# A change to a kernel

A Trainium2 kernel in raw Bass. Each change is traced through the code before it is run; then its result is given, and at the end why.

## The inputs

From the reference program:

~~~python
kernel_name = 'mk_adj_ffn_d2_adj_r2_1c24be'
~~~

The reference program's inputs, by name, type and shape:

~~~text
x: float32 [4096, 128]
adj: float32 [4096, 4096]
L0_gnn_W_in1: float32 [128, 256]
L0_gnn_b_in1: float32 [256]
L0_gnn_W_out1: float32 [256, 256]
L0_gnn_b_out1: float32 [256]
L0_gnn_W_self1: float32 [128, 256]
L0_gnn_b_self1: float32 [256]
L0_gnn_g1: float32 [256]
L0_gnn_be1: float32 [256]
L0_gnn_W_in2: float32 [256, 128]
L0_gnn_b_in2: float32 [128]
L0_gnn_W_out2: float32 [128, 128]
L0_gnn_b_out2: float32 [128]
L0_gnn_W_self2: float32 [256, 128]
L0_gnn_b_self2: float32 [128]
L0_gnn_g2: float32 [128]
L0_gnn_be2: float32 [128]
L0_ffn_gate_w: float32 [128, 8]
L0_ffn_gate_b: float32 [8]
L0_ffn_w1: float32 [8, 128, 512]
L0_ffn_b1: float32 [8, 512]
L0_ffn_w2: float32 [8, 512, 128]
L0_ffn_b2: float32 [8, 128]
L1_gnn_W: float32 [128]
L1_ffn_route_id: int32 [64]
L1_ffn_Wi: float32 [256, 128]
L1_ffn_bi: float32 [256]
L1_ffn_Wr: float32 [2, 16, 256, 256]
L1_ffn_br: float32 [2, 16, 256]
L1_ffn_Ws: float32 [2, 1, 256, 256]
L1_ffn_bs: float32 [2, 1, 256]
L1_ffn_Wo: float32 [128, 256]
L1_ffn_bo: float32 [128]
~~~

## The kernel

This version passes the check below. Parts that the changes do not touch are left out, as marked.

~~~python
from contextlib import ExitStack
import concourse.bass as bass
from concourse import mybir
F32 = mybir.dt.float32
BF16 = mybir.dt.bfloat16
I8 = mybir.dt.int8
I32 = mybir.dt.int32
U32 = mybir.dt.uint32
ALU = mybir.AluOpType
ACT = mybir.ActivationFunctionType
AX = mybir.AxisListType
ds = bass.ds
P = 128
N = 4096
D = 128
DH = 256
NT = N // P
BT = 4
BW = BT * P
NB = N // BW
HT = NT // 2
HALF = HT * BW
# ... lines 23 to 38 left out
E2 = 16
SEG = N // 64
SB = BW // SEG
KH = DH // P
L2 = 2
SH = SB // 2
NG = L2 * SB // SH
# ... lines 46 to 57 left out
CW = 2048
NC = HALF // CW
def build(nc, A, out):
    ctx = ExitStack()
    with ctx:
# ... lines 63 to 72 left out
        ring = [[sb(f"ring{s}{h}", [P, HALF]) for h in range(2)] for s in range(2)]
        S = sb("S", [P, NT * D])
        U = sb("U", [P, NT * D])
        R = sb("R", [P, NT * D])
        ident = sb("ident", [P, P])
# ... lines 78 to 80 left out
        W = sb("W", [P, 2 * DH + KH * 2 * D])
# ... lines 82 to 146 left out
        e_lim, e_sub = [R[:, CAP * (2 + i):CAP * (3 + i)] for i in range(2)]
        e_odd = R[:, CAP * 4:CAP * 5].bitcast(I32)
        e_tags = [R[:, CAP * 5 + 2 * CT * i:CAP * 5 + 2 * CT * (i + 1)].rearrange("p (t c) -> p t c", t=CT, c=2) for i in range(2)]
# ... lines 150 to 155 left out
        b_i = part(at, KH)
        b_r = part(at + KH, L2 * KH * E2)
        at += KH + L2 * KH * E2
        b_s = part(at, L2 * KH)
        w_g = part(at + L2 * KH, 1)
        at += L2 * KH + 1
        route_sb = part(at, N // SEG)[0:1].bitcast(I32)
        assert at + N // SEG <= WORK
        F2_INPUTS = [(w_i, "WiT"), (w_o, "WoT"), (b_o, "bo_bc"), (b_i, "bi"), (b_r, "br"), (b_s, "bs"),
                     (w_g, "gnn_W"), (route_sb[:, :], "route")]
        oT, x3_even, hn3, hT3, ob = [part(BW * i, BW) for i in range(5)]
        x3_odd = part(at + N // SEG, BW)
        assert at + N // SEG + BW <= WORK
        def x3_of(k):
            return (x3_even, x3_odd)[k % 2]
        h_b = part(5 * BW, KH * BW)
        h_a = U[:, 0:KH * BW]
        wst = [ring[0][1][:, KH * DH * i:KH * DH * (i + 1)] for i in range(L2 * SB)]
        SLICE = 4
        NS = L2 * E2 // SLICE
        def slice_of(i):
            l, c = i // (NS // L2), i % (NS // L2)
            return ring[0][l][:, c * SLICE * KH * DH:(c + 1) * SLICE * KH * DH].rearrange("p (e n) -> p e n", e=SLICE, n=KH * DH)
# ... lines 179 to 181 left out
        QP = NQ // 4
        SW = BW // 2
        tf = [ring[0][0][:, NQ * HC * i:NQ * HC * (i + 1)] for i in range(4)]
        T1, T2, T3, T4n = [v.rearrange("p (q c) -> p q c", q=NQ, c=HC) for v in tf]
        def form_buffer(v):
            return v.rearrange("p (q c) -> p q c", q=QP, c=SW)
        at = 4 * NQ * HC
        S1 = [form_buffer(ring[0][0][:, at + QP * SW * i:at + QP * SW * (i + 1)]) for i in range(2)]
        at += 2 * QP * SW
        S2 = [form_buffer(ring[0][0][:, at + QP * SW * i:at + QP * SW * (i + 1)]) for i in range(2)]
        at = KH * BW + 2 * BW
        S4 = [form_buffer(U[:, at + QP * SW * i:at + QP * SW * (i + 1)]) for i in range(2)]
        Eh = W[:, 0:SW]
        Fh = W[:, SW:2 * SW]
        sel_all = W[:, 2 * SW:2 * SW + P]
        sel_low = W[:, 2 * SW + P:2 * SW + 2 * P]
        def parts(qq):
            v = ring[1][qq // 2][:, qq % 2 * QUART:(qq % 2 + 1) * QUART].rearrange("p (q j i c) -> p q j i c", q=QP, j=2, i=2, c=SW)
# ... lines 200 to 202 left out
        SPLIT = range(1, NB)
        def quarters_done(b, qq):
            return 3 + (b - 1) * 4 + qq + 1
        def group_rows(g, m):
            at = m * BW + g * SH % SB * SEG
            return (h_b, h_a)[g * SH // SB][:, at:at + SH * SEG]
        HW = BW // 2
        H2 = BT // 2
        def turned(k, g, pair, m):
# ... lines 212 to 218 stand in the diff
        rstd3, nm3, ve3 = [e_rows[0][:, NT * i:NT * (i + 1)] for i in range(2, 5)]
        def tiles(ap, n=BT, w=D):
            return ap.rearrange("p (t d) -> p t d", t=n, d=w)
        sel = R[:, BW:BW + 1]
        identb = R[:, BW + 4:BW + 4 + P // 2].bitcast(BF16)
        empties = R[:, BW + 128:BW + 128 + BW // 2].bitcast(BF16)
        fill = U[:, 0:10 * ROW]
        t_at = 1536
        t_in1T = R[:, t_at:t_at + 256]
        t_out1 = R[:, t_at + 256:t_at + 768]
        t_in2T = R[:, t_at + 768:t_at + 1024]
        t_out2 = R[:, t_at + 1024:t_at + 1152]
        t_bin2 = R[:, t_at + 1152:t_at + 1280]
        t_bs2 = R[:, t_at + 1280:t_at + 1408]
        t_s1 = R[:, t_at + 1408:t_at + 1664]
        t_bin1 = R[:, t_at + 1664:t_at + 1664 + KH]
        t_b1 = R[0:2, t_at - 256:t_at]
        t_in1d = R[:, t_at - 512:t_at - 256]
        minus = R[:, t_at - 640:t_at - 512]
        at_last = R[0:2, t_at - 768:t_at - 640]
        WEIGHTS = ((R[:, t_at:t_at + 1664 + KH], "first_weights"), (t_b1, "first_biases"), (b_us[:, D:2 * D], "b_out2_bc"),
# ... lines 240 to 247 left out
        PA = [pb(f"PA{i}", [P, BW]) for i in range(2)]
        SR = pb("SR", [P, BW])
        SM = pb("SM", [P, BW])
        T = [pb(f"T{i}", [P, BW]) for i in range(2)]
        O = [pb(f"O{i}", [P, BW]) for i in range(2)]
        HB = [PA[0], PA[1], SR, SM]
        LB = [SR, SM, O[0], O[1]]
        YB = [O[0], O[1], T[0]]
# ... lines 256 to 342 left out
        s_cross = sem("s_cross")
        s_e = sem("s_e")
# ... lines 345 to 348 left out
        s_x3 = sem("s_x3")
# ... lines 350 to 353 left out
        s_hT3 = sem("s_hT3")
# ... lines 355 to 359 left out
        s_wg = [sem(f"s_wg{g}") for g in range(NG)]
        s_wu = sem("s_wu")
        s_l = sem("s_l")
# ... lines 363 to 365 left out
        s_rc = sem("s_rc")
        s_rt = sem("s_rt")
        s_last = [sem(f"s_last{h}") for h in range(2)]
        s_fin = sem("s_fin")
        s_x3b = sem("s_x3b")
        s_out = sem("s_out")
        s_stored = sem("s_stored")
        s_fin2 = sem("s_fin2")
        def load_quarter(eng, M, b, slot, q):
            at = q % 2 * QUART
            eng.dma_start(ring[slot][q // 2][:, at:at + QUART],
                          M[ds(b, 1), :, q * QUART:(q + 1) * QUART].rearrange("o p n -> (o p) n")).then_inc(s_ring[slot][q], 16)
# ... lines 378 to 388 left out
        def alone(eng):
            eng.sem_inc(ticks[eng], 1)
# ... lines 391 to 401 left out
        def _(sp):
# ... lines 403 to 405 left out
            def load_eighth(n):
                wide = QUART // 2
                done = s_ring[slot_of(0)][n // 2] if n % 2 else s_half[n // 2]
                sp.dma_start(ring[slot_of(0)][n // 4][:, n % 4 * wide:(n % 4 + 1) * wide],
                             adjc[ds(blk(0), 1), :, n * wide:(n + 1) * wide].rearrange("o p n -> (o p) n")).then_inc(done, 16)
# ... lines 411 to 416 left out
            for dst, name in WEIGHTS:
                sp.dma_start(dst, A[name]).then_inc(s_wts, 16)
# ... lines 419 to 442 left out
            def block_inputs(j, slot):
                sp.wait_ge(s_clean2, j - 1)
                alone(sp)
                sp.dma_start(thr2[slot][:, :], thr_d[ds(j, 1), :].to_broadcast([P, BW])).then_inc(s_thr2[slot], 16)
            def load_xb(j):
                sp.wait_ge(s_x1, j + 1)
                alone(sp)
                sp.dma_start(tiles(xb), x_t[:, ds(j * BT, BT), :]).then_inc(s_xb, 16)
# ... lines 451 to 480 left out
            def load_weights(e, par):
                sp.dma_start(e_w1[par], A["w1"][ds(e, 1)].rearrange("o p f -> (o p) f")).then_inc(s_ein[par], 16)
                sp.dma_start(e_w2[par], A["w2"][ds(e, 1)].rearrange("o p f -> (o p) f")).then_inc(s_ein[par], 16)
                sp.dma_start(e_b1[par], A["b1"][ds(e, 1)].rearrange("o p f -> (o p) f")).then_inc(s_ein[par], 16)
                sp.dma_start(e_b2[par], A["b2_bc"][ds(e, 1)].rearrange("o p f -> (o p) f")).then_inc(s_ein[par], 16)
# ... lines 486 to 488 left out
            for n, q in enumerate(ORDER2):
# ... lines 490 to 494 left out
                sp.dma_start(ring[0][q // 2][:, at:at + QUART], A["Wr"][q // 2, :, at:at + QUART]).then_inc(s_ring[0][q], 16)
            sp.wait_ge(s_sc, 16 * NT)
            def load_rows(e, par):
                sp.dma_start(tiles(e_rows[par], CT, ROW), disp_t[:, ds(e * CT, CT), :]).then_inc(s_rin[par], 16)
# ... lines 499 to 501 left out
            for dst, name in F2_INPUTS:
                sp.dma_start(dst, A[name]).then_inc(s_wts3, 16)
# ... lines 504 to 517 left out
            for c, (lo, hi) in enumerate(CHUNKS):
                sp.dma_start(tiles(R[:, lo * D:hi * D], hi - lo), y_t[:, lo:hi, :]).then_inc(s_yin[c], 16)
            def load_group(k, g):
                if k > 1:
                    sp.wait_ge(s_wu, (k - 2) * (L2 * SB) + (g + 1) * SH)
                    alone(sp)
                for n in range(g * SH, (g + 1) * SH):
                    l, s = n // SB, n % SB
                    e = sp.value_load(route_sb[0:1, ds((k - 1) * SB + s, 1)], min_val=0, max_val=E2 - 1)
                    sp.dma_start(wst[n], w_d[ds(e + l * E2, 1)].rearrange("o p n -> (o p) n")).then_inc(s_wg[g], 16)
            def refill3(b, q):
                if b - 1 in SPLIT:
                    sp.wait_ge(s_quart3, quarters_done(b - 1, q))
                elif q < 3:
                    sp.wait_ge(s_quart3, q + 1)
                else:
                    sp.wait_ge(s_agg3, 1)
                alone(sp)
                load_quarter(sp, adjT, b, 1, q)
            sp.wait_ge(s_wts3, 16 * len(F2_INPUTS))
            sp.wait_ge(s_wkept, 16 * NS)
            refill3(1, 0)
            refill3(1, 1)
            load_group(1, 0)
# ... lines 542 to 558 stand in the diff
            alone(sp)
            store_half(sp, 0)
            sp.wait_ge(s_stored, 16 * (NB - 1))
            for h in range(2):
                sp.wait_ge(s_last[h], 16)
        @block.scalar
        def _(act):
            def check(k, q):
# ... lines 567 to 574 left out
                for col in range(q * NC // 2, (q + 1) * NC // 2):
                    src = ring[slot][col // NC][:, col % NC * CW:(col % NC + 1) * CW]
                    act.drain()
                    last = nc.scalar.activation(junk, src, ACT.Gelu, scale=GELU_SCALE, accum_out=csum[slot][:, col:col + 1])
                if q == 3:
                    last.then_inc(s_cnt, 1)
            def evac_hT(k):
                act.wait_ge(s_hTp, k + 1)
                nc.scalar.copy(hT[k % 2], T[0][:, :]).then_inc(s_hT, 1)
            def normalise(k):
                act.wait_ge(s_rstd, k + 1)
                alone(act)
                for t in range(BT):
                    zt = z1[:, t * DH:(t + 1) * DH]
                    last = nc.scalar.activation(zt, zt, ACT.Identity, bias=nm[:, t:t + 1], scale=rstd[:, t:t + 1])
                last.then_inc(s_z, 1)
            def relu_h1(k):
# ... lines 592 to 594 left out
                for f in range(KH):
                    last = nc.scalar.activation(h1T[:, f * BW:(f + 1) * BW], T[f][:, :], ACT.Relu,
                                                bias=gb1[:, KH + f:KH + f + 1], scale=gb1[:, f:f + 1])
# ... lines 598 to 612 left out
            def step2(k, slot, rnd, prev, nxt):
# ... lines 614 to 617 left out
                nc.scalar.copy(p2T, PA[1 - slot][:, :]).then_inc(s_p2, 1)
                act.wait_ge(s_hn2p, k)
                nc.scalar.copy(hnT, T[1][:, :]).then_inc(s_hn2T, 1)
                if k == NB:
                    act.wait_ge(s_shift, 1)
                    for t in range(BT):
                        at = (NB - 1) * BW + t * D
                        last = nc.scalar.activation(rows[:, t * ROW:t * ROW + D], S[:, at:at + D], ACT.Identity,
                                                    bias=placed[:, BT + t:BT + t + 1], scale=rstd[:, t:t + 1])
# ... lines 627 to 630 left out
            def expert(e, par):
                act.wait_ge(s_xTp, e + 1)
                nc.scalar.copy(e_xT[:, 0:BW], T[0][:, :])
                nc.scalar.copy(e_xT[:, BW:CAP], T[1][:, 0:CAP - BW]).then_inc(s_xT, 1)
                act.wait_ge(s_ein[par], (e // 2 + 1) * 64)
                if e == E1 - 1:
                    for n, (lo, hi) in enumerate(LPARTS):
                        for f in range(FK):
                            q = n * FK + f
                            act.wait_ge(s_h1, e * (2 * FK) + q + 1)
                            nc.scalar.activation(e_hm[:, f * CAP + lo * P:f * CAP + hi * P], HB[q % 4][:, 0:(hi - lo) * P],
                                                 ACT.Relu, bias=e_b1[par][:, f:f + 1]).then_inc(s_hm, 1)
                    return
                for q in range(2 * FK):
                    f, c = q // 2, q % 2
                    act.wait_ge(s_h1, e * (2 * FK) + q + 1)
                    nc.scalar.activation(e_hm[:, f * CAP + c * CAP // 2:f * CAP + (c + 1) * CAP // 2], HB[q % 4][:, 0:CAP // 2],
                                         ACT.Relu, bias=e_b1[par][:, f:f + 1]).then_inc(s_hm, 1)
# ... lines 649 to 652 left out
            for c, (lo, hi) in enumerate(CHUNKS):
                if c >= FIRST:
                    act.wait_ge(s_rstd3, c + 1)
                    alone(act)
                    for t in range(lo, hi):
                        last = nc.scalar.activation(S[:, t * D:(t + 1) * D], R[:, t * D:(t + 1) * D], ACT.Identity,
                                                    bias=nm3[:, t:t + 1], scale=rstd3[:, t:t + 1])
                    last.then_inc(s_hid2, 1)
            def last_inputs():
                for h in range(2):
                    act.wait_ge(s_hn3p, NB + h)
                    nc.scalar.copy(hT3[:, h * HW:(h + 1) * HW], T[h][:, h * HW:(h + 1) * HW]).then_inc(s_hT3, 1)
                for h in range(2):
                    act.wait_ge(s_h0p, NB + h)
                    for m in range(KH):
                        last = nc.scalar.activation(h_last[:, m * BW + h * HW:m * BW + (h + 1) * HW], O[h][:, m * HW:(m + 1) * HW],
                                                    ACT.Relu, bias=b_i[:, m:m + 1])
                    last.then_inc(s_h0, 1)
                for g in range(NG):
                    act.wait_ge(s_la, g + 1)
                    alone(act)
                    rows = group_rows(g, 0)
                    nc.scalar.activation(rows, rows, ACT.Relu).then_inc(s_l, 1)
            def scaled_sum(k):
# ... lines 677 to 682 stand in the diff
                        e = act.value_load(route_sb[0:1, ds((NB - 1) * SB + s, 1)], min_val=0, max_val=E2 - 1)
                        last = nc.scalar.copy(b_last[:, :, s:s + 1], b_r.rearrange("p (lm e) -> p lm e", lm=L2 * KH, e=E2)[:, :, ds(e, 1)])
                    last.then_inc(s_bl, 1)
                    return
                if k == NB:
                    last_inputs()
# ... lines 689 to 718 stand in the diff
            store_half(act, 1)
        @block.gpsimd
        def _(pool):
            nc.gpsimd.memset(ident[:, :], 0.0)
            nc.gpsimd.memset(onesb[:, :], 1.0)
            nc.gpsimd.memset(ones[:, :], 1.0)
            nc.gpsimd.memset(neg_half[:, 0:8], -0.5)
            pool.drain()
            nc.gpsimd.affine_select(out=ident[:, :], in_=ident[:, :], compare_op=ALU.not_equal, fill=1.0, base=0,
# ... lines 728 to 731 left out
            def inv_sqrt(n, var, s_in, at_in, s_out, nth, ve=ve, rstd=rstd):
# ... lines 733 to 737 left out
                nc.gpsimd.tensor_tensor(rstd[:, 0:n], ve[:, 0:n], neg_half[:, 0:1].to_broadcast([P, n]), ALU.pow).then_inc(s_out, 1)
# ... lines 739 to 745 left out
            nc.gpsimd.affine_select(out=minus, in_=ident[:, :], compare_op=ALU.not_equal, fill=-1.0, base=-LAST,
                                    pattern=[[0, P]], channel_multiplier=1)
            pool.drain()
            nc.gpsimd.tensor_copy(identb, ident[:, :])
# ... lines 750 to 764 left out
            def own_T2(k):
# ... lines 766 to 770 left out
                nc.gpsimd.tensor_tensor(R[:, at], R[:, at], own, ALU.add).then_inc(s_own, 1)
# ... lines 772 to 817 left out
            def store_rows(k):
                pool.wait_ge(s_out, k + 1)
                alone(pool)
                nc.gpsimd.dma_start(out_t[:, ds((k - 1) * BT, BT), :], tiles(ob)).then_inc(s_stored, 16)
            def add_bias(k, normed):
                pool.wait_ge(s_hn3, normed)
                alone(pool)
                nc.gpsimd.tensor_tensor(tiles(x3_of(k)), tiles(x3_of(k)), b_o.unsqueeze(1).to_broadcast([P, BT, D]), ALU.add).then_inc(s_x3b, 1)
# ... lines 826 to 834 stand in the diff
            store_rows(NB - 1)
            add_bias(NB, NB + 1)
        @block.vector
        def _(dve):
            mv8 = tiles(mv[:, :], 8, 2)
            def stats(tile_of, n, first=0):
# ... lines 841 to 875 left out
            def mask_block(slot, th, tmp):
                for h in range(2):
                    with dve.Fori(0, HT) as t:
                        piece = ring[slot][h][:, ds(t * BW, BW)]
# ... lines 880 to 883 left out
            def verdict(k):
                dve.wait_ge(s_sums, k + 1)
                alone(dve)
                nc.vector.tensor_copy(ms, SM[:, 0:BT])
                nc.vector.tensor_scalar(sumc, SM[:, 0:BT], EPS, None, ALU.add)
                nc.vector.tensor_scalar(nn, SM[:, 0:BT], 0.0, None, ALU.is_le)
# ... lines 890 to 971 left out
            def self_rows(k):
                for u in range(2):
# ... lines 974 to 976 left out
                    nc.vector.tensor_copy(z1[:, some], O[u][:, :]).then_inc(s_zpre, 1)
# ... lines 978 to 991 left out
            def layer2_inputs(k):
                dve.drain()
                for u in range(2):
                    dve.wait_ge(s_u2, k * 2 + u + 1)
                    alone(dve)
                    src = O[u].rearrange("p (t c) -> p t c", t=2, c=2 * D)
# ... lines 998 to 1004 left out
            def aggregate(k):
                dve.wait_ge(s_agg, k + 1)
                alone(dve)
                nc.vector.tensor_copy(aT, PA[k % 2][:, :]).then_inc(s_raw, 1)
# ... lines 1009 to 1014 left out
            def fold_weights():
# ... lines 1016 to 1027 left out
                nc.vector.tensor_copy(b_us[:, 0:D], O[1][:, 2 * D:3 * D]).then_inc(s_wready, 1)
# ... lines 1029 to 1189 left out
            nc.vector.memset(small[:, 8:12], 0.0).then_inc(s_out, 1)
# ... lines 1191 to 1302 left out
            def raw_rows(k, g):
                dve.wait_ge(s_wu, (k - 1) * (L2 * SB) + (g + 1) * SH)
                alone(dve)
                if g >= 2:
                    dve.wait_ge(s_rt, (k - 1) * NG + g - 1)
                    alone(dve)
                nc.vector.tensor_copy(raw[g % 2], LB[g][:, :]).then_inc(s_rc, 1)
            def relu_rows(k, g):
                l, s = g * SH // SB, g * SH % SB
                dve.wait_ge(s_rt, (k - 1) * NG + g + 1)
                alone(dve)
                for m in range(KH):
                    src = (T, PA)[g % 2][m][:, 0:SH * SEG]
                    bias = b_last[:, l * KH + m, s:s + SH].unsqueeze(2).to_broadcast([P, SH, SEG])
# ... lines 1317 to 1322 left out
            def last_hn3():
                x3 = x3_of(NB)
                dve.wait_ge(s_agg3, NB)
                alone(dve)
                for h in range(2):
                    at = slice(h * HW, (h + 1) * HW)
                    nc.vector.tensor_scalar(oT[:, at], PA[1][:, at], w_g[:, 0:1], None, ALU.mult).then_inc(s_oT, 1)
                for h in range(2):
# ... lines 1331 to 1333 left out
                    nc.vector.tensor_tensor(x3[:, at], O[h][:, at], R[:, ds((NB - 1) * BW + h * HW, HW)], ALU.add)
                    dve.drain()
                    stats(lambda t: x3[:, t * D:(t + 1) * D], (h + 1) * H2, h * H2).then_inc(s_mv4, 1)
                for h in range(2):
                    dve.wait_ge(s_rstd4, NB + h)
                    alone(dve)
                    for t in range(h * H2, (h + 1) * H2):
                        c = slice(t * D, (t + 1) * D)
                        last = nc.vector.tensor_scalar(hn3[:, c], x3[:, c], mv8[:, t, 0:1], rstd[:, t:t + 1], ALU.subtract, ALU.mult)
                    last.then_inc(s_hn3, 1)
                out_rows3(NB - 1)
                dve.wait_ge(s_bl, 1)
                alone(dve)
                for l in range(L2):
                    for g in (2 * l, 2 * l + 1):
                        raw_rows(NB, g)
                    for g in (2 * l, 2 * l + 1):
                        relu_rows(NB, g)
            def row_forms():
                nc.vector.tensor_tensor(sel_all[:, 0:HC], ident[:, 0:HC], ident[:, HC:P], ALU.add)
                nc.vector.tensor_tensor(sel_all[:, HC:P], ident[:, 0:HC], ident[:, HC:P], ALU.add)
                nc.vector.tensor_copy(sel_low[:, 0:HC], ident[:, 0:HC])
                nc.vector.tensor_tensor(sel_low[:, HC:P], ident[:, 0:HC], ident[:, HC:P], ALU.add)
# ... lines 1357 to 1388 left out
            def add_cross(b):
                dve.wait_ge(s_e, b)
                alone(dve)
                nc.vector.tensor_tensor(Fh, PA[0][:, SW:BW], Eh, ALU.add).then_inc(s_f, 1)
                dve.drain()
            def add_outer(b):
                dve.wait_ge(s_quart3, quarters_done(b, 3))
                alone(dve)
                nc.vector.tensor_tensor(Eh[HC:P, :], PA[1][HC:P, SW:BW], Eh[HC:P, :], ALU.add).then_inc(s_ef, 1)
            def aggregate_rows(k):
# ... lines 1399 to 1405 stand in the diff
                x3 = x3_of(k)
                dve.wait_ge(s_rstd4, k)
                alone(dve)
                for t in range(BT):
                    c = slice(t * D, (t + 1) * D)
                    last = nc.vector.tensor_scalar(hn3[:, c], x3[:, c], mv8[:, t, 0:1], rstd[:, t:t + 1], ALU.subtract, ALU.mult)
                last.then_inc(s_hn3, 1)
            def out_rows3(k):
                dve.wait_ge(s_x3b, k)
                alone(dve)
                if k > 1:
                    dve.wait_ge(s_stored, (k - 1) * 16)
                    alone(dve)
                dve.wait_ge(s_fin, k)
# ... lines 1420 to 1425 stand in the diff
                sum_forms(k, 1)
                cross_forms(k, 1)
# ... lines 1428 to 1456 stand in the diff
            second_forms(1, 0)
            third_forms(1, 0)
            for k in SPLIT:
                split_step(k)
            add_outer(NB - 1)
            last_hn3()
# ... lines 1463 to 1466 left out
            for h in range(2):
                at = slice(h * BW // 2, (h + 1) * BW // 2)
                dve.wait_ge(s_fin, NB + h)
                alone(dve)
                nc.vector.tensor_tensor(ob[:, at], T[h][:, at], x3_of(NB)[:, at], ALU.add).then_inc(s_out, 1)
            dve.drain()
        @block.tensor
        def _(pe):
            def weight_products():
# ... lines 1476 to 1479 left out
                for kk in range(KH):
                    nc.tensor.matmul(O[0][:, 0:DH], t_in1d[:, kk * P:(kk + 1) * P], t_out1[:, kk * DH:(kk + 1) * DH], start=kk == 0, stop=kk == KH - 1)
                for kk in range(KH):
                    nc.tensor.matmul(O[1][:, kk * D:(kk + 1) * D], t_in2T[:, kk * P:(kk + 1) * P], t_out2, start=True, stop=True)
                nc.tensor.matmul(O[1][:, 2 * D:3 * D], t_bin2, t_out2, start=True, stop=True).then_inc(s_wprod, 1)
            def keep_warm(n, moving, bank):
                for _ in range(n):
                    nc.tensor.matmul(bank[:, :], ident[:, :], moving, start=True, stop=True)
            def column_sums(k):
                pe.wait_ge(s_raw, k + 1)
                for t in range(BT):
                    last = nc.tensor.matmul(SM[:, t:t + 1], aT[:, t * P:(t + 1) * P], sel[:, 0:1], start=True, stop=True)
# ... lines 1492 to 1495 left out
            def sum_verdict(k):
                pe.wait_ge(s_bad, k + 1)
                nc.tensor.matmul(SM[0:1, 2 * BT:2 * BT + 1], bad, ones[:, 0:1], start=True, stop=True).then_inc(s_flag, 1)
            def products(X, slot, lo, hi, s_quarter, order=range(NT), bank=None):
                out_T = PA[slot if bank is None else bank]
                for n in range(lo, hi):
                    t = order[n]
                    mm = nc.tensor.matmul(out_T[:, :], X[:, t * D:(t + 1) * D], ring[slot][t // HT][:, (t % HT) * BW:(t % HT + 1) * BW],
# ... lines 1504 to 1507 left out
            def products1(k, lo, hi):
                slot = slot_of(k)
                for t in range(lo, hi):
# ... lines 1511 to 1520 left out
                    mm = nc.tensor.matmul(PA[k % 2][:, :], S[:, t * D:(t + 1) * D], ring[slot][t // HT][:, (t % HT) * BW:(t % HT + 1) * BW],
# ... lines 1522 to 1532 left out
            def out_rows(k):
                pe.wait_ge(s_aT, k + 1)
                for t in range(BT):
                    if t % 2 == 0:
                        pe.wait_ge(s_zpre, k * 2 + t // 2 + 1)
                    nc.tensor.matmul(O[t // 2][:, t % 2 * DH:(t % 2 + 1) * DH], aT[:, t * P:(t + 1) * P], W_io, start=True, stop=True).then_inc(s_o1, 1)
# ... lines 1539 to 1598 left out
            def tail_d(k):
# ... lines 1600 to 1603 left out
                nc.tensor.matmul(SM[:, BT * E1:2 * BT * E1], onesb[:, :], oh, start=True, stop=True).then_inc(s_cum, 1)
# ... lines 1605 to 1724 left out
            def first_pairs(k, qq, lo=0, hi=QP):
                c = (k - 1) * 4 + qq
                q11 = parts(qq)[0]
                pe.wait_ge(s_form, 4 * c + 3)
                for q in range(lo, hi):
                    pair(PA[0], slice(0, SW), B11[:, qq * QP + q, :], q11[:, q, :], T2[:, qq * QP + q, :], S2[c % 2][:, q, :],
                         start=qq == 0 and q == 0)
            def cross_pairs(k, qq):
                c = (k - 1) * 4 + qq
                s3 = parts(qq)[2]
                pe.wait_ge(s_form, 4 * c + 2)
                for q in range(0, QP, 2):
                    mm = pair(PA[0], slice(SW, BW), T3[:, qq * QP + q, :], s3[:, q, :], T3[:, qq * QP + q + 1, :], s3[:, q + 1, :])
                if qq == 3:
                    mm.then_inc(s_cross, 1)
            def right_pairs(k, qq, lo=0, hi=QP):
                c = (k - 1) * 4 + qq
                q22 = parts(qq)[3]
                if qq == 0:
                    pe.wait_ge(s_oT, k + 2)
                pe.wait_ge(s_form, 4 * c + 1)
                for q in range(lo, hi):
                    pair(PA[1], slice(SW, BW), T4n[:, qq * QP + q, :], q22[:, q, :], T1[:, qq * QP + q, :], S1[c % 2][:, q, :],
                         start=qq == 0 and q == 0)
            def left_pairs(k, qq, lo=0, hi=QP):
                c = (k - 1) * 4 + qq
                q12 = parts(qq)[1]
                pe.wait_ge(s_form, 4 * c + 4)
                for q in range(lo, hi):
                    mm = pair(PA[1], slice(0, SW), B21[:, qq * QP + q, :], q12[:, q, :], B22[:, qq * QP + q, :], S4[c % 2][:, q, :])
                if hi == QP:
                    mm.then_inc(s_quart3, 1)
            def select(b):
                pe.wait_ge(s_ef, b)
                for h in range(2):
                    some = slice(h * HC, (h + 1) * HC)
                    nc.tensor.matmul(PA[1][some, SW:BW], sel_all[:, some], Fh, start=False, stop=True, skip_group_check=True)
                for h in range(2):
                    some = slice(h * HC, (h + 1) * HC)
                    mm = nc.tensor.matmul(PA[1][some, 0:SW], sel_low[:, some], Eh, start=False, stop=True, skip_group_check=True)
                mm.then_inc(s_agg3, 1)
            def turn_sum_half(h):
                pe.wait_ge(s_oT, NB + 2 + h)
                for t in range(h * H2, (h + 1) * H2):
                    last = nc.tensor.transpose(O[h][:, t * P:(t + 1) * P], oT[:, t * P:(t + 1) * P], ident[:, :])
                last.then_inc(s_oTt, 1)
            def turn_hn3_half(h):
                pe.wait_ge(s_hn3, NB + h)
                pe.wait_ge(s_l, (NB - 1) * NG - 1 + h)
                for t in range(h * H2, (h + 1) * H2):
                    last = nc.tensor.transpose(T[h][:, t * P:(t + 1) * P], hn3[:, t * P:(t + 1) * P], ident[:, :])
                last.then_inc(s_hn3p, 1)
            def h0_half(h):
                pe.wait_ge(s_hT3, NB + h)
                for m in range(KH):
                    last = nc.tensor.matmul(O[h][:, m * HW:(m + 1) * HW], w_i[:, m * P:(m + 1) * P], hT3[:, h * HW:(h + 1) * HW], start=True, stop=True)
                last.then_inc(s_h0p, 1)
# ... lines 1782 to 1795 stand in the diff
                for m in range(KH):
                    for h in range(2):
                        at = m * P + h * HC
                        last = nc.tensor.matmul(O[m][h * HC:(h + 1) * HC, :], w_i[:, at:at + HC], hT3, start=True, stop=True)
# ... lines 1800 to 1809 stand in the diff
                    pe.wait_ge(s_l, (k - 1) * NG + g - SB // SH + 1)
                    if k == NB:
                        pe.wait_ge(s_lv, g - SB // SH + 1)
                pe.wait_ge(s_wg[g], 16 * SH * k)
                for pair in range(SH // 2):
                    s0 = half * SH + 2 * pair
                    n0 = l * SB + s0
                    for kk in range(KH):
                        for c in range(2):
                            s = s0 + c
                            mm = nc.tensor.matmul(LB[g][c * SEG:(c + 1) * SEG, pair * DH:(pair + 1) * DH],
                                                  src[:, kk * BW + s * SEG:kk * BW + (s + 1) * SEG],
                                                  wst[n0 + c][:, kk * DH:(kk + 1) * DH], start=kk == 0, stop=kk == KH - 1)
                            if kk == KH - 1:
# ... lines 1824 to 1829 stand in the diff
            def out_proj(k):
                if k < NB:
                    pe.wait_ge(s_l, k * NG)
                for t in range(BT):
                    if k == NB and t % 2 == 0:
                        pe.wait_ge(s_l, (k - 1) * NG + 3 + t // 2)
                        pe.wait_ge(s_lv, 3 + t // 2)
                    for kk in range(KH):
                        for h in range(2):
                            at = kk * BW + t * P + h * HC
                            mm = nc.tensor.matmul((T[t // 2] if k == NB else PA[0] if k == NB - 1 else SR)[h * HC:(h + 1) * HC, t * D:(t + 1) * D], h_a[:, at:at + HC],
                                                  w_o[:, kk * D:(kk + 1) * D], start=kk == 0, stop=kk == KH - 1)
                    if t == BT - 1 or k == NB and t == 1:
                        mm.then_inc(s_fin, 1)
# ... lines 1844 to 1849 stand in the diff
                    pe.wait_ge(s_f, k - 1)
                first_pairs(k, 0)
                if k > 1:
                    select(k - 1)
                cross_pairs(k, 0)
# ... lines 1855 to 1886 stand in the diff
                turn_sum_half(1)
                keep_warm(3, S[:, 0:BW], PA[1])
                turn_hn3_half(0)
                keep_warm(1, S[:, 0:BW], PA[1])
                turn_hn3_half(1)
                h0_half(0)
                h0_half(1)
                out_proj(NB - 1)
                layer(k, 0)
                turn_routed(k, 0)
                turn_routed(k, 1)
                layer(k, 1)
                turn_routed(k, 2)
                turn_routed(k, 3)
                out_proj(k)
            pe.wait_ge(s_oT, 1)
            products3(0, 1, 0, NT).then_inc(s_agg3, 1)
            for k in SPLIT:
                split_block(k)
            last3(NB)
def kernel(**inputs):
# ... lines 1908 to 1918 left out
    def rep(v):
        return _np.broadcast_to(v.reshape(-1, P).T[:, :, None], (P, v.size // P, P)).reshape(P, -1)
    L = {
        "x": g["x"],
        "adj_cols": cols(g["adj"]),
        "adjT_cols": cols(g["adj"].T),
        "x_cols": g["x"].reshape(NT, P, D).transpose(1, 0, 2).reshape(P, NT * D),
        "first_weights": _np.concatenate([
            by_part(_np.ascontiguousarray(g["L0_gnn_W_in1"].T)).reshape(P, -1), by_part(g["L0_gnn_W_out1"]).reshape(P, -1),
            g["L0_gnn_W_in2"].T, g["L0_gnn_W_out2"], rep(g["L0_gnn_b_in2"]), bc(g["L0_gnn_b_self2"]), g["L0_gnn_W_self1"],
            g["L0_gnn_b_in1"].reshape(KH, P).T], axis=1),
# ... lines 1930 to 1932 left out
        "gb1": _np.concatenate([g["L0_gnn_g1"].reshape(KH, P).T, g["L0_gnn_be1"].reshape(KH, P).T], axis=1),
# ... lines 1934 to 1943 left out
        "WiT": g["L1_ffn_Wi"].T,
        "bi": g["L1_ffn_bi"].reshape(KH, P).T,
        "Wr": g["L1_ffn_Wr"].reshape(L2, E2, DH, KH, P).transpose(0, 4, 1, 3, 2).reshape(L2, P, E2 * KH * DH),
        "br": g["L1_ffn_br"].reshape(L2, E2, KH, P).transpose(3, 0, 2, 1).reshape(P, L2 * KH * E2),
        "WsT": g["L1_ffn_Ws"].reshape(L2, DH, KH, P).transpose(3, 0, 2, 1).reshape(P, L2 * KH * DH),
        "bs": g["L1_ffn_bs"].reshape(L2, KH, P).transpose(2, 0, 1).reshape(P, L2 * KH),
        "WoT": by_part(_np.ascontiguousarray(g["L1_ffn_Wo"].T)).reshape(P, -1),
# ... lines 1951 to 1962 left out
~~~

## The check

Each version is built for the chip and then run in the instruction-level simulator with its race detector on. The run must end, and the outputs must be finite and agree with the reference within bounds. A version can fail by a data race, a semaphore race, a deadlock, NaN or inf, wrong values, a read of memory that it has not written, or a refusal by the build. The simulator fills memory that was never written with NaN and refuses most reads of bytes that still belong to an earlier tile. The race detector takes semaphore waits and drains, with what follows from them, as order. Queue order serves between TensorE's matmuls and transposes, except in the row-tile case below; on another engine it does not order a compute instruction's write after an earlier compute instruction's read, whatever the distance. It also counts as data races, when nothing orders them, two engines on one PSUM bank and 32-partition quadrant, reads included; two matmuls from different row tiles of one tiling mode into one bank and quadrant; and two Pool instructions in which different Q7 cores both read or both write the same 16 partitions, the cores being counted from each operand's start partition. A wait on an engine's compute instruction covers its earlier compute instructions. Most reads of SBUF or PSUM bytes last written under another tensor's name are refused, padding included.

## Change 1, to the kernel above

~~~diff
--- before.py
+++ after.py
@@ -212,7 +212,7 @@
             if k == NB:
                 return (T, PA)[g % 2][m][:, pair * P:(pair + 1) * P]
             return T[g % 2][:, (pair * KH + m) * P:(pair * KH + m + 1) * P]
-        h_last = ring[1][0][:, 0:KH * BW]
+        h_seventh, h_last = [ring[1][0][:, KH * BW * i:KH * BW * (i + 1)] for i in range(2)]
         b_last = small[:, 48:48 + L2 * KH * SB].rearrange("p (lm s) -> p lm s", lm=L2 * KH, s=SB)
         raw = [U[:, KH * BW + BW * i:KH * BW + BW * (i + 1)] for i in range(2)]
         mv3 = e_rows[0][:, 0:2 * NT]
@@ -542,17 +542,17 @@
             load_group(1, 1)
             refill3(1, 2)
             refill3(1, 3)
-            load_group(1, 2)
-            load_group(1, 3)
             for b in range(2, NB):
                 refill3(b, 0)
                 refill3(b, 1)
+                load_group(b - 1, 2)
+                load_group(b - 1, 3)
+                refill3(b, 2)
                 load_group(b, 0)
                 load_group(b, 1)
-                refill3(b, 2)
-                load_group(b, 2)
-                load_group(b, 3)
                 refill3(b, 3)
+            load_group(NB - 1, 2)
+            load_group(NB - 1, 3)
             for g in range(NG):
                 load_group(NB, g)
             sp.wait_ge(s_out, NB + 1)
@@ -677,6 +677,20 @@
                 act.wait_ge(s_agg3, k)
                 act.wait_ge(s_oTt, k)
                 nc.scalar.activation(oT, PA[1][:, :], ACT.Copy, scale=w_g[:, 0:1]).then_inc(s_oT, 1)
+            def relu_group(k, g):
+                l = g * SH // SB
+                dst = (h_b, h_a)[l]
+                for n in range(g * SH, (g + 1) * SH):
+                    s = n % SB
+                    e = act.value_load(route_sb[0:1, ds((k - 1) * SB + s, 1)], min_val=0, max_val=E2 - 1)
+                    if s % SH == 0:
+                        act.wait_ge(s_rt, (k - 1) * NG + g + 1)
+                        alone(act)
+                    for m in range(KH):
+                        src = turned(k, g, s % SH // 2, m)[:, s % 2 * SEG:(s % 2 + 1) * SEG]
+                        last = nc.scalar.activation(dst[:, m * BW + s * SEG:m * BW + (s + 1) * SEG], src, ACT.Relu,
+                                                    bias=b_r[:, ds(e + (l * KH + m) * E2, 1)])
+                last.then_inc(s_l, 1)
             def step3(k, slot, rnd, prev, nxt):
                 if not prev:
                     for s in range(SB):
@@ -689,30 +703,34 @@
                     return
                 if k == 1:
                     scaled_sum(1)
+                else:
+                    relu_group(k - 1, 0)
+                    relu_group(k - 1, 1)
                 act.wait_ge(s_hn3p, k)
-                nc.scalar.copy(hT3, T[1][:, :]).then_inc(s_hT3, 1)
+                nc.scalar.copy(hT3, SM[:, :]).then_inc(s_hT3, 1)
+                if k > 1:
+                    relu_group(k - 1, 2)
+                if 1 < k < NB - 1:
+                    relu_group(k - 1, 3)
                 act.wait_ge(s_h0p, k)
+                if 1 < k < NB - 1:
+                    act.wait_ge(s_fin, k - 1)
+                    alone(act)
+                dst = h_seventh if k == NB - 1 else h_a
                 for m in range(KH):
-                    last = nc.scalar.activation(h_a[:, m * BW:(m + 1) * BW], O[m][:, :], ACT.Relu, bias=b_i[:, m:m + 1])
+                    last = nc.scalar.activation(dst[:, m * BW:(m + 1) * BW], O[m][:, :], ACT.Relu, bias=b_i[:, m:m + 1])
                 last.then_inc(s_h0, 1)
-                for n in range(L2 * SB):
-                    l, s = n // SB, n % SB
-                    dst = (h_b, h_a)[l]
-                    if n == SB and k in SPLIT:
-                        act.wait_ge(s_cross, k)
-                        nc.scalar.copy(Eh, PA[0][:, 0:SW]).then_inc(s_e, 1)
-                    if n == L2 * SB - SH // 2 and k + 1 < NB:
-                        scaled_sum(k + 1)
-                    e = act.value_load(route_sb[0:1, ds((k - 1) * SB + s, 1)], min_val=0, max_val=E2 - 1)
-                    if s % SH == 0:
-                        act.wait_ge(s_rt, (k - 1) * NG + n // SH + 1)
-                        alone(act)
-                    for m in range(KH):
-                        src = turned(k, n // SH, s % SH // 2, m)[:, s % 2 * SEG:(s % 2 + 1) * SEG]
-                        last = nc.scalar.activation(dst[:, m * BW + s * SEG:m * BW + (s + 1) * SEG], src, ACT.Relu,
-                                                    bias=b_r[:, ds(e + (l * KH + m) * E2, 1)])
-                    if s % SH == SH - 1:
-                        last.then_inc(s_l, 1)
+                if k == NB - 1:
+                    relu_group(k - 1, 3)
+                    relu_group(k, 0)
+                    relu_group(k, 1)
+                act.wait_ge(s_cross, k)
+                nc.scalar.copy(Eh, PA[0][:, 0:SW]).then_inc(s_e, 1)
+                if k + 1 < NB:
+                    scaled_sum(k + 1)
+                if k == NB - 1:
+                    relu_group(k, 2)
+                    relu_group(k, 3)
             peeled(act, step3, lambda k: step3(k, 0, 0, True, False))
             act.wait_ge(s_out, NB + 2)
             alone(act)
@@ -826,9 +844,9 @@
             first_power = 8 + XC
             for k in range(1, NB):
                 inv_sqrt(BT, mv8[:, 0:BT, 1], s_mv4, k, s_rstd4, first_power + k)
+                add_bias(k, k)
                 if k > 1:
                     store_rows(k - 1)
-                add_bias(k, k)
             for h in range(2):
                 some = slice(h * H2, (h + 1) * H2)
                 inv_sqrt(H2, mv8[:, some, 1], s_mv4, NB + h, s_rstd4, first_power + NB + h, ve[:, some], rstd[:, some])
@@ -1399,7 +1417,7 @@
                 x3 = x3_of(k)
                 dve.wait_ge(s_oTt, k + 1)
                 alone(dve)
-                nc.vector.tensor_tensor(x3, T[0][:, :], R[:, ds((k - 1) * BW, BW)], ALU.add).then_inc(s_x3, 1)
+                nc.vector.tensor_tensor(x3, SM[:, :], R[:, ds((k - 1) * BW, BW)], ALU.add).then_inc(s_x3, 1)
                 dve.drain()
                 stats(lambda t: x3[:, t * D:(t + 1) * D], BT).then_inc(s_mv4, 1)
             def normed(k):
@@ -1420,6 +1438,12 @@
                 alone(dve)
                 nc.vector.tensor_tensor(ob, (PA[0] if k == NB - 1 else SR)[:, :], x3_of(k), ALU.add).then_inc(s_out, 1)
                 dve.drain()
+            def second_layer_rows(k):
+                raw_rows(k, 2)
+                raw_rows(k, 3)
+            def first_layer_rows(k):
+                raw_rows(k, 0)
+                raw_rows(k, 1)
             def split_step(k):
                 if k > 1:
                     add_outer(k - 1)
@@ -1428,29 +1452,33 @@
                 second_forms(k, 1)
                 third_forms(k, 1)
                 aggregate_rows(k)
-                if k > 1:
-                    out_rows3(k - 1)
-                normed(k)
                 sum_forms(k, 2)
                 cross_forms(k, 2)
+                normed(k)
+                if k == NB - 1:
+                    second_layer_rows(k - 1)
                 second_forms(k, 2)
                 third_forms(k, 2)
                 sum_forms(k, 3)
+                if 1 < k < NB - 1:
+                    second_layer_rows(k - 1)
                 cross_forms(k, 3)
                 second_forms(k, 3)
-                raw_rows(k, 0)
                 third_forms(k, 3)
-                raw_rows(k, 1)
-                if k + 1 in SPLIT:
+                if k < NB - 1:
                     sum_forms(k + 1, 0)
+                    if k > 1:
+                        out_rows3(k - 1)
                     cross_forms(k + 1, 0)
-                add_cross(k)
-                if k + 1 in SPLIT:
+                    first_layer_rows(k)
+                    add_cross(k)
                     second_forms(k + 1, 0)
-                raw_rows(k, 2)
-                raw_rows(k, 3)
-                if k + 1 in SPLIT:
                     third_forms(k + 1, 0)
+                else:
+                    first_layer_rows(k)
+                    out_rows3(k - 1)
+                    add_cross(k)
+                    second_layer_rows(k)
             row_forms()
             sum_forms(1, 0)
             cross_forms(1, 0)
@@ -1782,14 +1810,14 @@
             def turn_sum(k):
                 pe.wait_ge(s_oT, k + 2)
                 if k > 1:
-                    pe.wait_ge(s_l, (k - 1) * NG - 1)
+                    pe.wait_ge(s_rc, (k - 2) * NG + 2)
                 for t in range(BT):
-                    last = nc.tensor.transpose(T[0][:, t * P:(t + 1) * P], oT[:, t * P:(t + 1) * P], ident[:, :])
+                    last = nc.tensor.transpose(SM[:, t * P:(t + 1) * P], oT[:, t * P:(t + 1) * P], ident[:, :])
                 last.then_inc(s_oTt, 1)
             def turn_hn3(k):
                 pe.wait_ge(s_hn3, k)
                 for t in range(BT):
-                    last = nc.tensor.transpose(T[1][:, t * P:(t + 1) * P], hn3[:, t * P:(t + 1) * P], ident[:, :])
+                    last = nc.tensor.transpose(SM[:, t * P:(t + 1) * P], hn3[:, t * P:(t + 1) * P], ident[:, :])
                 last.then_inc(s_hn3p, 1)
             def h0(k):
                 pe.wait_ge(s_hT3, k)
@@ -1800,10 +1828,10 @@
                 last.then_inc(s_h0p, 1)
             def routed(k, g):
                 l, half = g * SH // SB, g % (SB // SH)
-                src = (h_last if k == NB else h_a, h_b)[l]
+                src = (h_last if k == NB else h_seventh if k == NB - 1 else h_a, h_b)[l]
                 if g == 0:
                     pe.wait_ge(s_h0, k)
-                    pe.wait_ge(s_out, min(k, NB - 1))
+                    pe.wait_ge(s_out, k if k < NB - 1 else k - 1)
                 elif g == 1 and k == NB:
                     pe.wait_ge(s_h0, NB + 1)
                 if l == 1:
@@ -1824,6 +1852,8 @@
                                 mm.then_inc(s_wu, 1)
             def turn_routed(k, g):
                 pe.wait_ge(s_rc, (k - 1) * NG + g + 1)
+                if 1 < k < NB and g < 2:
+                    pe.wait_ge(s_l, (k - 1) * NG + g - 1)
                 for c in range(SH // 2 * KH):
                     last = nc.tensor.transpose(turned(k, g, c // KH, c % KH), raw[g % 2][:, c * P:(c + 1) * P], ident[:, :])
                 last.then_inc(s_rt, 1)
@@ -1844,6 +1874,9 @@
             def layer(k, l):
                 routed(k, 2 * l)
                 routed(k, 2 * l + 1)
+            def turn_layer(k, l):
+                turn_routed(k, 2 * l)
+                turn_routed(k, 2 * l + 1)
             def split_block(k):
                 pe.wait_ge(s_tform, 1)
                 if k > 1:
@@ -1855,32 +1888,50 @@
                 right_pairs(k, 0)
                 turn_sum(k)
                 if k > 1:
-                    out_proj(k - 1)
+                    turn_layer(k - 1, 0)
                 left_pairs(k, 0)
                 right_pairs(k, 1)
                 first_pairs(k, 1)
-                turn_hn3(k)
-                cross_pairs(k, 1)
-                left_pairs(k, 1, 0, 2)
-                h0(k)
-                left_pairs(k, 1, 2)
-                right_pairs(k, 2)
-                layer(k, 0)
-                first_pairs(k, 2)
-                turn_routed(k, 0)
-                turn_routed(k, 1)
-                cross_pairs(k, 2)
-                left_pairs(k, 2)
-                first_pairs(k, 3)
-                cross_pairs(k, 3)
-                layer(k, 1)
-                right_pairs(k, 3)
-                if k == NB - 1:
+                if k < NB - 1:
+                    cross_pairs(k, 1)
+                    left_pairs(k, 1)
+                    if k > 1:
+                        layer(k - 1, 1)
+                    right_pairs(k, 2)
+                    turn_hn3(k)
+                    if k > 1:
+                        turn_layer(k - 1, 1)
+                    first_pairs(k, 2)
+                    h0(k)
+                    cross_pairs(k, 2)
+                    left_pairs(k, 2)
+                    if k > 1:
+                        out_proj(k - 1)
+                    first_pairs(k, 3)
+                    layer(k, 0)
+                    cross_pairs(k, 3)
+                    right_pairs(k, 3)
                     left_pairs(k, 3)
-                turn_routed(k, 2)
-                turn_routed(k, 3)
-                if k < NB - 1:
+                else:
+                    layer(k - 1, 1)
+                    cross_pairs(k, 1)
+                    left_pairs(k, 1)
+                    turn_hn3(k)
+                    turn_layer(k - 1, 1)
+                    right_pairs(k, 2)
+                    h0(k)
+                    first_pairs(k, 2)
+                    layer(k, 0)
+                    cross_pairs(k, 2)
+                    left_pairs(k, 2)
+                    turn_layer(k, 0)
+                    out_proj(k - 1)
+                    first_pairs(k, 3)
+                    cross_pairs(k, 3)
+                    layer(k, 1)
+                    right_pairs(k, 3)
                     left_pairs(k, 3)
+                    turn_layer(k, 1)
             def last3(k):
                 select(NB - 1)
                 turn_sum_half(0)
~~~

### Trace

1. Hunks in order.
 - `h_seventh`/`h_last` become ring[1][0] columns 0:1024 and 1024:2048.
 - SP moves `load_group(b-1, 2..3)` into trip b and `load_group(b, 0..1)` before `refill3(b, 3)`.
 - ACT: `relu_group` replaces the n loop; groups of k-1 run inside step k; hT3 is read from SM; `Eh` and `scaled_sum(k+1)` move to the end.
 - Pool: `add_bias(k)` goes before `store_rows(k-1)`.
 - DVE: x3 is read from SM, and raw rows and `out_rows3` move.
 - PE: turns go to SM, with new waits on s_rc, s_l and s_out, and layer 1 of k-1 runs in block k.

2. Constants: NB=8, NG=4, SH=4, SB=8, KH=2, BW=512. LB is SR, SM, O0, O1. SPLIT is 1..7. `range`, `k == 1` and `k in SPLIT` show k to be a Python integer in the steps.

3. SP order against PE.
 - Trip b=2: `refill3(2,0)` needs left_pairs(1,0); `load_group(1,2)` has no wait.
 - Trip b=4: `load_group(3,2)` waits s_wu 1*16+12=28, which is layer(2,1) group 2 in PE block 3. `load_group(4,0)` waits 2*16+4=36, which is layer(3,0), also in block 3. `refill3(4,3)` waits for left_pairs(3,3), issued after that layer.
 - End: `load_group(7,2)` waits 5*16+12=92, layer(6,1) in block 7, and its user layer(7,1) comes later.
 Nothing points forward. PE raises s_wu in the order layer(k-1,1), layer(k,0), so the counts keep their meaning. Each s_wg[g] reaches 64k before the next load of that group can start.

4. Bank SM has four users per block.
 - Does turn_sum(k) overwrite layer(k-1,0) group 1 unread? `pe.wait_ge(s_rc, (k - 2) * NG + 2)` is raw_rows(k-1,1): 2 at k=2, 22 at k=7.
 - turn_hn3(k) waits s_hn3 k, and `normed` follows the SM read of aggregate_rows on DVE.
 - layer(k,0) group 1 follows h0(k), which waits s_hT3 k, the ACT read of SM.
 All three successions are ordered.

5. Bank SR. out_proj(k-1) writes SR after turn_routed(k-1,0) has waited for raw_rows(k-1,0). layer(k,0) then writes SR, waiting `s_out` at k. The memset's `then_inc(s_out, 1)` makes out_rows3(j) give j+1, so s_out k means out_rows3(k-1) has read. At k=7 the order reverses: layer(7,0) waits s_out 6 (out_rows3(5)), turn_layer(7,0) waits for raw_rows(7,0), then out_proj(6) writes. layer(8,0) waits 7, which is out_rows3(6).

6. Banks T. turn_routed(k,0) waits s_l (k-1)*4-1, relu_group(k-1,2); turn_routed(k,1) waits one more. turn_routed(k,2) follows layer(k,1), whose s_l waits are (k-1)*4+1 and +2, groups 0 and 1. At k=1 the groups 0 and 1 skip the wait, but no earlier group of this phase exists, and s_rc and s_h0 order them after DVE and ACT.

7. Banks O. h0(k) follows turn_layer(k-1,1), which waits for raw_rows(k-1,2) and (k-1,3). layer(k,1) follows layer(k,0), whose `s_h0` k is ACT's read of O. For k=8, turn_sum_half follows turn_layer(7,1).

8. Buffers.
 - h_a: the middle h0 copy waits `s_fin` k-1, so out_proj(k-1) has read it. Does that block? PE issues h0(k), then out_proj(k-1), which waits s_l (k-1)*4; ACT runs relu_group(k-1,3) before waiting for h0p. No cycle.
 - At k=7 out_proj(6) comes after layer(7,0), so the h_a wait would be circular; `dst = h_seventh if k == NB - 1` avoids it. `routed` reads the same name for k=7.
 - h_seventh overlays quarter 0 of block 7. ACT writes it after s_h0p 7; PE's pair reads of that quarter precede h0(7), and DVE's forms for it precede them by s_form. Quarter 1 starts at column 4096.
 - relu_group(7,2) writes h_a after turn_routed(7,2), later than out_proj(6) on PE.
 - h_b: relu_group(7,0) waits s_rt 25, a turn after layer(6,1).
 - raw: raw_rows(k,0) has no s_rt wait. Its reader is turn_routed(k-1,2); the s_wu wait is for layer(k,0), which PE issues after that turn in both branches. Covered.
 - x3: aggregate_rows(k) overwrites x3_of(k-2), whose reader out_rows3(k-2) ran in DVE step k-1 and ends in `dve.drain()`.

9. Deadlock, middle trip k=4.
 - DVE: second_layer_rows(3) needs layer(3,1). PE reaches it after left_pairs(4,1), whose forms are earlier; it needs s_l 9 and 10, ACT's first groups of step 4, which need turn_layer(3,0).
 - PE then needs normed(4), issued earlier than second_layer_rows(3) on DVE.
 - layer(4,0) needs s_out 4, so out_rows3(3), which stands after sum_forms(5,0). That needs quarter 0 of block 5, freed by left_pairs(4,0). The wait inside sum_forms is in left-out lines; the two S1 buffers call for right_pairs(4,2), which PE issues before layer(4,0).
 - out_rows3(3) also needs s_fin 3, s_x3b 3 and s_stored 32; store_rows(2) ran in Pool trip 3.
 - cross_pairs(4,3) has its forms, then Eh, then add_cross after first_layer_rows(4), and select(4) in block 5.
 This trip closes.

10. Deadlock, k=7.
 PE layer(6,1), then turn_hn3(7), then turn_layer(6,1): DVE gives normed(7), then raw_rows(6,2..3). ACT: hT3, relu(6,2), h0 copy, relu(6,3), (7,0), (7,1), then Eh. PE's layer(7,0) and turn_layer(7,0) precede cross_pairs(7,3), and layer(7,1) needs only relu(7,0) and (7,1). DVE out_rows3(6) follows first_layer_rows(7), and out_proj(6) follows turn_layer(7,0). add_cross(7) comes before second_layer_rows(7), and Eh does not need the latter. relu(7,2) and (7,3) give s_l 28 for turn_hn3_half.

11. Could the PA banks collide? ACT reads PA[0] after cross_pairs(k,3), with both PA[0] products of quarter 3 already issued; the next writer waits `s_f`. PA[1]: add_outer waits for left_pairs(k,3), which follows right_pairs(k,3) in both branches. In every quarter, left_pairs stays last among its four readers, so refills keyed on s_quart3 remain safe. The Trainium skill's rule for PSUM is ordering per bank and quadrant, and these waits supply it.

12. s_form order: sum, cross, second, third per quarter is kept in both DVE branches; inserted rows only separate them. Pool: add_bias(k) waits s_hn3 k only, and normed(k) needs the inv_sqrt before it on Pool and stands before out_rows3(k-1) on DVE, so moving add_bias(k) ahead of store_rows(k-1) closes no cycle. s_l and s_oT order on ACT stay monotone: scaled_sum(k+1) gives k+3, as right_pairs(k+1,0) expects.

13. Weighing: no fault found. The riskiest new access is out_proj(6) sharing SR with layer(7,0), closed by the s_rc wait in turn_routed(7,0); next is the h_seventh overlay, closed by s_h0p 7. The remaining doubt is the form waits in left-out lines. The forecast is that the version will pass.

Verdict before the run: it passes the check (chance of passing: 83 in 100).

### Result

The version passed the check.

## Why change 1 passed

A near version failed with a data race:

~~~text
PsumBankConflict: PSUM bank conflict (core 0): PE WRITE(T1) and the earlier Activation READ(T1) both use PSUM bank 5, partitions 0-31, and nothing orders them: the earlier instruction is Activation instruction #497 and engine PE is only synchronized with Activation instructions through #489.
Prior Instruction I-5496 : ACT Activation out=[dt.float32@U_set+960:[[4096, 128], [1, 64]]] in=[dt.float32@T1_set+448:[[512, 128], [1, 64]], dt.float32@work_set:R[Activation_tmp_5494][[5696, 128], [1, 1]], 1, 0] func=ActivationFunctionType.Relu  update:S[s_l]++1
[cut]
~~~

From that version to this one:

~~~diff
--- before.py
+++ after.py
@@ -1853,4 +1853,6 @@
             def turn_routed(k, g):
                 pe.wait_ge(s_rc, (k - 1) * NG + g + 1)
+                if 1 < k < NB and g < 2:
+                    pe.wait_ge(s_l, (k - 1) * NG + g - 1)
                 for c in range(SH // 2 * KH):
                     last = nc.tensor.transpose(turned(k, g, c // KH, c % KH), raw[g % 2][:, c * P:(c + 1) * P], ident[:, :])
~~~

The sharpest place is bank T1 in block 7. `relu_group(6, 3)` reads `T[1]`, and `turn_routed(7, 1)` overwrites it.

Through k = 6 the turn comes after `out_proj(k-1)`, whose `pe.wait_ge(s_l, k * NG)` covers that read. The kernel before the change had that order for every k. Block 7 now issues `turn_layer(k, 0)` before `out_proj(k - 1)`, so PE's latest ACT wait there is `s_h0` 7 in `layer(7, 0)`. ACT runs `relu_group(6, 3)` after that h0 copy.

The added `pe.wait_ge(s_l, (k - 1) * NG + g - 1)` gives 24 for k = 7, g = 1, which is group 3 of block 6.

The near version lacks only this wait. Its message names an ACT read at T1+448, written to U+960: s = 7, m = 1, the last of the group's 8 activations. PE is synchronized through #489 and the read is #497, exactly 8 later. That the pair is block 7's is likely; the message prints no k.

The deciding rule comes from the message and the Trainium skill alike: two engines on one PSUM bank and quadrant need an order.

On a chip. No chip run of this version is shown, and a pass in the simulator leaves that open.

The trace in hindsight. The forecast was right. Step 6 decided it, reading the added wait as `relu_group(k-1,2)` and "one more"; it did not see that only k = 7, g = 1 depends on it. Step 13 ranked the SR and h_seventh accesses as riskier.

Step 4: "four users per block" is three PE writers of SM: `turn_sum`, `turn_hn3` and layer 0's group 1.
Step 10: "layer(7,1) needs only relu(7,0) and (7,1)" omits `pe.wait_ge(s_wg[g], 16 * SH * k)`.
Step 11: "the next writer waits `s_f`" fails after block 7: `out_proj(7)` writes PA[0], ordered through `select`'s `s_ef` 7.

Steps 8, 9, 11 and 12 rested partly on left-out form waits; the pass settles that doubt for the simulator.

To carry over. When a reordering moves a PSUM write ahead of an instruction whose wait also covered an earlier read of that bank, check the peeled last block separately for a wait on that read.
